# A change to a kernel

A Trainium2 kernel in raw Bass. Each change is traced through the code before it is run; then its result is given, and at the end why.

## The inputs

The reference program's inputs, by name, type and shape:

~~~text
x: float32 [3125, 128]
src: int32 [100000]
dst: int32 [100000]
edge_weight: float32 [100000]
edge_weight_n2: float32 [100000]
edge_weight1: float32 [100000, 1]
L0_gnn_W0: float32 [128, 128]
L0_gnn_b0: float32 [128]
L0_gnn_W1: float32 [128, 128]
L0_gnn_b1: float32 [128]
L0_gnn_W2: float32 [128, 128]
L0_gnn_b2: float32 [128]
L1_gnn_kernel: float32 [128, 128]
L1_gnn_kernel_attention: float32 [256, 1]
L2_gnn_Wq: float32 [128, 128]
L2_gnn_Wk: float32 [128, 128]
L2_gnn_We: float32 [1, 128]
L2_gnn_Wv: float32 [128, 128]
L2_gnn_Wo: float32 [128, 128]
L2_gnn_bo: float32 [128]
L2_gnn_g1: float32 [128]
L2_gnn_b1: float32 [128]
L2_gnn_W1: float32 [128, 256]
L2_gnn_bf1: float32 [256]
L2_gnn_W2: float32 [256, 128]
L2_gnn_bf2: float32 [128]
L2_gnn_g2: float32 [128]
L2_gnn_b2: float32 [128]
L3_gnn_decay_lam: float32 [1]
~~~

## The kernel

This version passes the check below. Parts that the changes do not touch are left out, as marked.

~~~python
import math
from contextlib import ExitStack, contextmanager
import concourse.bass as bass
from concourse import mybir
F32 = mybir.dt.float32
BF16 = mybir.dt.bfloat16
FP16 = mybir.dt.float16
I32 = mybir.dt.int32
ALU = mybir.AluOpType
ACT = mybir.ActivationFunctionType
AX_X = mybir.AxisListType.X
P = 128
N = 3125
D = 128
E = 100000
NB = -(-N // P)
NP = NB * P
# ... lines 18 to 20 left out
NG = 100
# ... lines 22 to 24 left out
MAX_ROUNDS = -(-N // W) + 1
BLK = 16
NBK = -(-N // BLK)
HB = NBK // 2
# ... lines 29 to 38 left out
STREAM = [(c, min(CW, N - c)) for c in range(0, NP, CW)]
HS = 5
NSL = NB // HS
CH = 400
NC = NP // CH
# ... lines 44 to 53 left out
def gnn(nc, x, src, dst, edge_weight, edge_weight_n2, edge_weight1, W0, b0, W1, b1, W2, b2, k1, ka,
# ... lines 55 to 57 left out
    def sb(name, shape, dt=F32):
        return stacks[-1].enter_context(nc.sbuf_tensor(name, shape, dt))
# ... lines 60 to 66 left out
    def sem(name):
        live.append(nc.alloc_semaphore(name=name))
        return live[-1]
# ... lines 70 to 77 left out
    def ahead(eng, *sems):
        for s in sems:
            eng.sem_inc(s, 1)
    V = nc.vector
    with ctx:
# ... lines 83 to 91 left out
        rel = sb("dst_rel", [P, NG, TILES])
        relc = sb("dst_rel_round", [P, NG, TILES])
# ... lines 94 to 99 left out
        LO = sb("blk_src_lo", [P, TB, NBK])
# ... lines 101 to 107 left out
        epst = sb("epst", [P, 1])
# ... lines 109 to 121 left out
        big_ps = ctx.enter_context(nc.psum_tensor("psum", [P, 8, 512], F32))
        ps = [big_ps[:, i, :] for i in range(8)]
        def reg_rounds(eng):
            return eng.value_load(rounds_i[0:1, 0:1], min_val=1, max_val=MAX_ROUNDS)
        def reg_general(eng):
# ... lines 127 to 133 stand in the diff
                    nc.tensor.matmul(ps[c][:, 0:CH], centre_w[:], chunk(XT, c), start=True, stop=True).then_inc(mm, 1)
                pe.wait_ge(pos, 1)
                for b in range(NB):
                    pe.wait_ge(sqd, (b * P + P - 1) // CH + 1)
                    last = nc.tensor.matmul(ps[0][:, b:b + 1], SQ[:, b * P:(b + 1) * P], mean_w[:, 0:1], start=True, stop=True)
                last.then_inc(var, 1)
                pe.wait_ge(pos, NC)
                pe.wait_ge(std, 1)
            def act_part(act):
# ... lines 143 to 152 stand in the diff
                V.reciprocal(RS[:], RS[:]).then_inc(inv, 1)
            return pe_part, act_part, dve_part, pos, inv
        def spread(bank, col, c):
            c0, w = CHUNKS[c]
            for j in range(w // P):
# ... lines 158 to 163 left out
        H0T, RS0 = sb("l0_hT", [P, NP]), sb("l0_inv_std", [P, NB])
        HR = sb("l0_h_rows", [P, 2, NB, D])
        DC, SC, MASK = (sb(f"l0_{s}", [P, NB]) for s in ("dinv", "row_scale", "has_degree"))
        WC = sb("blk_w", [P, TB, NBK])
        outer = stage()
        outer.__enter__()
        DL = sb("blk_dl", [P, TB, NBK])
        with stage():
            HI = sb("blk_hi", [P, TB, NBK])
# ... lines 173 to 175 left out
            j16 = sb("j16", [HB, 2])
            before = sb("before_block", [SROWS, NBK])
            qf, qi = sb("row_of_block", [HB, 2]), sb("row_of_block_i", [HB, 2], I32)
            grow = sb("search_rows", [HB, 2, SRL], I32)
            glt = sb("search_less", [HB, 2, SRL])
            gcnt = sb("search_count", [HB, 2])
            ptrf, ptri = sb("block_ptr", [HB, 2]), sb("block_ptr_i", [HB, 2], I32)
            c_dst, c_src = sb("c_dst", [HB, 2, CAP], I32), sb("c_src", [HB, 2, CAP], I32)
            c_w, c_n, c_w3 = sb("c_w", [HB, 2, CAP]), sb("c_n", [HB, 2, CAP]), sb("c_w3", [HB, 2, CAP])
            c_dl, c_hi, c_lo = sb("c_dl", [HB, 2, CAP]), sb("c_hi", [HB, 2, CAP]), sb("c_lo", [HB, 2, CAP])
# ... lines 186 to 192 stand in the diff
            r_dst, r_src, r_max = (HR[0:NR, 1, :, :].rearrange("p b d -> p (b d)")[:, i * GE:(i + 1) * GE] for i in range(3))
            b2c = sb("row_min_max", [NR, 2])
            xrows = HR[:, 0, :, :]
            names = (["pad_dst", "pad_src", "pad_attr", "pad_x", "iota16", "j16", "ones", "ident0", "ident", "iota400", "mean", "eps"]
                     + [f"win{i}" for i in range(6 * TB)] + ["pad_rel", "pad_srcI", "pad_attr2", "pad_base"])
            at = {n: i + 1 for i, n in enumerate(names)}
            made = sem("constants_made")
# ... lines 200 to 206 stand in the diff
            b_pe, b_cp = sem("bases_transposed"), sem("bases_ready")
# ... lines 208 to 214 stand in the diff
            def block_group(r, a, h):
                return [r[:, h, t * P:(t + 1) * P] for t in range(TB)], HB, a[:, :, h * HB:(h + 1) * HB], TB
            groups = [block_group(r, a, h) for r, a in ((c_w, WC), (c_lo, LO), (c_hi, HI), (c_dl, DL), (c_w3, W3C)) for h in range(2)]
            n_blk = len(groups)
# ... lines 219 to 230 stand in the diff
                        sp.dma_start(row[0:NR - 2, :], a[0:most].rearrange("(g e) -> g e", e=GE)).then_inc(rows_ld, 16)
                    sp.wait_ge(made, at["pad_attr"])
                    for row, a in arrays:
                        sp.dma_start(row[NR - 2:NR - 1, :], a[most:full].rearrange("(g e) -> g e", g=1)).then_inc(rows_ld, 16)
                        sp.dma_start(row[NR - 1:NR, 0:REST], a[full:E].rearrange("(g e) -> g e", g=1)).then_inc(rows_ld, 16)
                    for i, w_ in enumerate([W0, W1, W2, Wo, Wq, Wk, Wv]):
# ... lines 237 to 242 left out
                def _(pool):
# ... lines 244 to 247 left out
                    pool.wait_ge(made, at["pad_attr"])
                    G.memset(xrows[:, NB - 1, :], 0.0).then_inc(made, 1)
                    G.iota(iota16[:], [[BLK, NBK]], base=0, channel_multiplier=0, allow_small_or_imprecise_dtypes=True).then_inc(made, 1)
                    G.iota(j16[:], [[BLK * HB, 2]], base=0, channel_multiplier=BLK, allow_small_or_imprecise_dtypes=True).then_inc(made, 1)
                    G.memset(ones[:], 1.0).then_inc(made, 1)
                    G.memset(ident[:], 0.0).then_inc(made, 1)
                    pool.wait_ge(made, at["ident0"])
# ... lines 255 to 262 left out
                    pool.wait_ge(made, at["win9"])
                    for t in range(TB):
                        G.memset(wlo[96:HB, 1, t:t + 1], float(WIN_LAST2[t][0])).then_inc(made, 1)
                        G.memset(whi[96:HB, 1, t:t + 1], float(sum(WIN_LAST2[t]))).then_inc(made, 1)
                    pool.wait_ge(made, at["win19"])
                    for t in range(TB):
                        for tab, bound in ((wlo, WIN_LAST1[t][0]), (whi, sum(WIN_LAST1[t]))):
                            G.affine_select(out=tab[96:HB, 1, t:t + 1], in_=tab[96:HB, 1, t:t + 1], compare_op=ALU.not_equal,
                                            fill=float(bound), base=-1, pattern=[[0, 1]], channel_multiplier=1).then_inc(made, 1)
                    pool.wait_ge(made, at["win29"])
                    pool.wait_ge(srch, 4)
# ... lines 274 to 276 left out
                    pool.wait_ge(srch, 9)
                    for arr, rows, got in ((dst, c_dst, blk_g[0]), (src, c_src, blk_g[1]), (edge_weight, c_w, blk_g[2]),
                                           (edge_weight_n2, c_n, blk_g[3])):
# ... lines 280 to 282 left out
                    G.memset(rel[:, NR:NG, :], float(E)).then_inc(made, 1)
                    G.memset(srcI[:, NR:NG, :], 0).then_inc(made, 1)
                    G.memset(attr[:, NR:NG, :], 0.0).then_inc(made, 1)
                    pool.wait_ge(made, at["pad_attr2"])
                    G.memset(base0[:, NR:NG], 0.0).then_inc(made, 1)
                def copies(eng, copy, done, mine):
                    for i in mine:
                        parts, rows, to, n = groups[i]
                        eng.wait_ge(t_pe, i + 1)
# ... lines 292 to 316 stand in the diff
                    dve.wait_ge(made, at["mean"])
                    V.tensor_tensor(centre_w[:], ident[:], mean_w[:], ALU.subtract).then_inc(wx, 1)
                    dve.wait_ge(fst_ld, 16)
                    V.tensor_copy(first_f[:], first_i[:]).then_inc(srch, 1)
                    dve.wait_ge(srch, 1)
                    dve.wait_ge(made, at["j16"])
                    V.tensor_scalar(before[:], iota16[0:SROWS, :], first_f[:], None, ALU.is_gt).then_inc(srch, 1)
                    dve.wait_ge(srch_pe, 1)
                    V.tensor_scalar(qf[:], ps[7][0:HB, 0:2], -1.0, 0.0, ALU.add, ALU.max).then_inc(srch, 1)
                    dve.wait_ge(srch, 3)
                    V.tensor_copy(qi[:], qf[:]).then_inc(srch, 1)
                    dve.wait_ge(srch_g, 32)
                    for h in range(2):
                        V.tensor_scalar(glt[:, h, :], grow[:, h, :], j16[:, h:h + 1], None, ALU.is_lt).then_inc(srch, 1)
                    dve.wait_ge(srch, 6)
                    V.tensor_reduce(gcnt[:], glt[:], AX_X, ALU.add).then_inc(srch, 1)
                    dve.wait_ge(srch, 7)
                    V.scalar_tensor_tensor(out=ptrf[:], in0=qf[:], scalar=float(SRL), in1=gcnt[:], op0=ALU.mult, op1=ALU.add).then_inc(srch, 1)
                    dve.wait_ge(srch, 8)
                    V.tensor_scalar(ptri[:], ptrf[:], float(E - CAP), None, ALU.min).then_inc(srch, 1)
# ... lines 337 to 340 left out
                    dve.wait_ge(blk_g[0], 32)
                    for h in range(2):
                        V.tensor_scalar(c_dl[:, h, :], c_dst[:, h, :], j16[:, h:h + 1], None, ALU.subtract).then_inc(csteps, 1)
                    dve.wait_ge(blk_g[1], 32)
                    V.tensor_scalar(c_loi[:], c_src[:], P - 1, None, ALU.bitwise_and).then_inc(csteps, 1)
                    V.tensor_scalar(c_hii[:], c_src[:], 7, None, ALU.arith_shift_right).then_inc(csteps, 1)
                    dve.wait_ge(csteps, 4)
                    V.tensor_copy(c_hi[:], c_hii[:]).then_inc(csteps, 1)
                    V.tensor_copy(c_lo[:], c_loi[:]).then_inc(csteps, 1)
                    dve.wait_ge(blk_g[3], 32)
                    dve.wait_ge(cexp, 1)
                    V.tensor_tensor(c_w3[:], c_w3[:], c_n[:], ALU.mult).then_inc(csteps, 1)
                    dve.wait_ge(made, at["win29"])
                    v = lambda a: a[:].rearrange("p h (t e) -> p (h t) e", t=TB)
# ... lines 355 to 376 stand in the diff
                    dve.wait_ge(rsteps, 1)
                    V.tensor_reduce(b2c[:, 0:1], r_dst[:], AX_X, ALU.min).then_inc(rsteps, 1)
                    V.scalar_tensor_tensor(out=r_max[:], in0=r_dst[:], scalar=float(NP), in1=r_dst[:], op0=ALU.is_lt, op1=ALU.mult).then_inc(rsteps, 1)
                    dve.wait_ge(rsteps, 4)
                    V.tensor_reduce(b2c[:, 1:2], r_max[:], AX_X, ALU.max).then_inc(rsteps, 1)
                    V.tensor_scalar(r_dst[:], r_dst[:], b2c[:, 0:1], None, ALU.subtract).then_inc(rsteps, 1)
                    copies(dve, V.tensor_copy, t_dve, range(n_blk + 1, len(groups), 2))
# ... lines 384 to 387 left out
                    V.tensor_tensor(basef[:, 0:NR], basef[:, 0:NR], base0[:, 0:NR], ALU.subtract).then_inc(b_cp, 1)
                    dve.wait_ge(b_cp, 3)
                    V.tensor_reduce(stat[0:1, 0:1], basef[:, 0:NR], AX_X, ALU.max).then_inc(b_cp, 1)
# ... lines 391 to 403 left out
                    V.tensor_scalar(weB[:], weB[:], 1.0 / DH ** 0.5, None, ALU.mult).then_inc(wx, 1)
                    dve.wait_ge(wx, 2)
                    V.tensor_tensor(wk, wk, weB[:], ALU.mult).then_inc(wx, 1)
                    V.tensor_copy(ident16[:], ident[:]).then_inc(wx, 1)
# ... lines 408 to 412 left out
                def _(pe):
                    pe.wait_ge(srch, 2)
                    pe.wait_ge(made, at["ones"])
                    for h in range(2):
                        last = nc.tensor.matmul(ps[7][0:HB, h:h + 1], before[:, h * HB:(h + 1) * HB], ones[0:SROWS, 0:1], start=True, stop=True)
                    last.then_inc(srch_pe, 1)
                    pe.wait_ge(made, at["ident"])
                    pe.wait_ge(x_ld, 48)
                    for i, b in enumerate(range(0, NB, 4)):
                        if i >= 3:
                            pe.wait_ge(x_cp, i - 2)
# ... lines 424 to 432 stand in the diff
                            last = nc.tensor.transpose(ps[i % 4][:, t * rows:(t + 1) * rows], part, ident[0:rows, 0:rows])
# ... lines 434 to 447 stand in the diff
                    pe.wait_ge(rsteps, 5)
                    nc.tensor.transpose(ps[7][0:1, 0:NR], b2c[:, 0:1], ident[0:NR, 0:NR])
# ... lines 450 to 456 stand in the diff
            retire()
        def first_rows(name, row_banks, banks_free):
            steps, root, made, by_act, by_dve = (
                sem(f"{name}_{s}") for s in ("steps", "root", "rows_made", "rows_by_act", "rows_by_dve"))
            n = len(CHUNKS)
            OWN = HR[:, 1, :, :]
            def pe_rows(pe):
                for c, (c0, w) in enumerate(CHUNKS):
                    if c == n - 3:
                        banks_free(pe)
                    for j in range(w // P):
                        last = nc.tensor.matmul(row_banks[c][:, j * P:(j + 1) * P], H0T[:, c0 + j * P:c0 + (j + 1) * P], wW[0], start=True, stop=True)
                    last.then_inc(made, 1)
                pe.wait_ge(by_act, n - n // 2)
                pe.wait_ge(by_dve, n // 2)
            def act_part(act):
# ... lines 473 to 475 left out
                for c, (c0, w) in enumerate(CHUNKS):
                    if c % 2 == 0:
                        act.wait_ge(made, c + 1)
                        for j in range(w // P):
                            b = c0 // P + j
                            last = nc.scalar.activation(HR[:, 0, b, :], row_banks[c][:, j * P:(j + 1) * P], ACT.Copy, scale=SC[:, b:b + 1])
                        last.then_inc(by_act, 1)
            def dve_part(dve):
                V.tensor_tensor(OWN, DINV[:].rearrange("p (b e) -> p b e", e=P), ident[:, None, :].to_broadcast([P, NB, P]), ALU.mult).then_inc(steps, 1)
                dve.wait_ge(steps, 1)
                V.tensor_reduce(SC[:], OWN, AX_X, ALU.add).then_inc(steps, 1)
# ... lines 487 to 494 left out
                V.tensor_tensor(SC[:], DC[:], RS0[:], ALU.mult).then_inc(steps, 1)
                dve.wait_ge(steps, 7)
                for c, (c0, w) in enumerate(CHUNKS):
# ... lines 498 to 505 left out
        def build(name, weights, dense, counting):
            SL, AHEAD = 3, 2
            with stage():
# ... lines 509 to 534 left out
                def cols(j):
                    o = 0
                    for t, (a, n) in enumerate(windows(j)):
# ... lines 538 to 544 left out
                with nc.Block() as block:
# ... lines 546 to 613 left out
                    def _(act):
                        def weigh(j):
                            act.wait_ge(s_lb, j + 1)
                            for t in range(TB):
                                last = nc.scalar.activation(LW[:, j % SL, t, :], LB[:, j % SL, t, :], ACT.Copy, scale=weights[:, t, j:j + 1])
# ... lines 619 to 621 left out
                        for j in range(NBK):
# ... lines 623 to 628 left out
                            at = j % 16 * BLK
                            nc.scalar.copy(AS[:, g % 2, :, at:at + BLK], A_PS[q][:, 0:BLK * NB].rearrange("p (d h) -> p h d", h=NB)).then_inc(s_ev, 1)
                            if counting:
                                if j % 8 == 0 and b >= 2:
                                    act.wait_ge(s_cst[b % 2], 16 * (b // 2))
                                at = j % 8 * BLK
                                nc.scalar.copy(CS[:, b % 2, :, at:at + BLK], C_PS[q][:, 0:BLK * NB].rearrange("p (d h) -> p h d", h=NB)).then_inc(s_cev, 1)
# ... lines 636 to 669 left out
        def round_setup(dve, sems, r):
            upd, opened = sems
            v = r * 3
            V.tensor_scalar(relc[:], relc[:], float(W), None, ALU.subtract).then_inc(upd, 1)
# ... lines 674 to 677 left out
            dve.sem_inc(opened, 1)
        def round_reset(dve, reset):
            V.tensor_scalar(relc[:], rel[:], float(W), None, ALU.add).then_inc(reset, 1)
            V.tensor_scalar(basef[:], base0[:], float(W), None, ALU.subtract).then_inc(reset, 1)
            dve.wait_ge(reset, 2)
        def general(name, dense, decayed, degrees, load_first=None, sp_loaded=None):
# ... lines 684 to 706 left out
            if degrees:
                fr_rows, fr_act, fr_dve = first_rows("again", [ps[i] for i in (6, 4, 5, 3, 0, 1, 2)], lambda pe: None)
                g_again, g_loaded = sem(f"{name}_again"), sem(f"{name}_loaded")
# ... lines 710 to 714 left out
            def sp_part(sp):
# ... lines 716 to 724 left out
                with sp.If(R > 1), sp.Fori(0, R - 1) as r:
                    with sp.Fori(0, NG) as g:
                        n = r * NG + g
                        sp.wait_ge(opened, r + 1)
                        sp.sem_inc(g_go, 1)
                        b = sp.value_load(basei[0:1, bass.ds(g, 1)], min_val=0, max_val=LAST)
                        sp.wait_ge(g_free, n + 1)
                        sp.sem_inc(g_go, 1)
                        sp.dma_start(ST[:, :, :], dense[:, :, bass.ds(b, W)]).then_inc(g_ld, 16)
                        sp.wait_ge(f_add, n * NB + NB + 1)
                        sp.sem_inc(g_go, 1)
                        sp.dma_start(dense[:, :, bass.ds(b, W)], ST[:, :, :]).then_inc(g_st, 16)
                        sp.wait_ge(g_st, n * 16 + 16)
                        sp.sem_inc(g_free, 1)
                with sp.If(R > 1):
                    if degrees:
                        load_first(sp, g_loaded)
                    sp.sem_inc(over, 1)
            def act_part(act):
                R = reg_general(act)
                with act.If(R > 1):
                    act.wait_ge(g_wld, 96)
                    nc.scalar.activation(GP[:, 1, :, :], GW[:], ACT.Exp, scale=lam[:]).then_inc(g_exp, 1)
                    if degrees:
                        act.wait_ge(g_again, 1)
                        fr_act(act)
                    act.wait_ge(over, 1)
            def dve_part(dve):
# ... lines 753 to 767 left out
                with dve.If(R > 1), dve.Fori(0, R - 1) as r:
                    round_setup(dve, [upd, opened], r)
                    with dve.Fori(0, NG) as g:
                        n = r * NG + g
                        tiles = lambda a: a.rearrange("p g t -> p (g t)")
                        at = bass.ds(g, 1)
                        shape = [P, TILES, W]
                        V.tensor_tensor(OHD[:], iota64[:, None, :].to_broadcast(shape),
                                        tiles(relc[:, at, :])[:, :, None].to_broadcast(shape), ALU.is_equal).then_inc(f_eq, 1)
                        dve.wait_ge(f_eq, n + 1)
                        V.tensor_tensor(OHW[:], OHD[:], tiles(GW[:, at, :])[:, :, None].to_broadcast(shape), ALU.mult).then_inc(f_oh, 1)
                        V.tensor_tensor(LOH[:], iota400[:, None, 0:P].to_broadcast([P, TILES, P]),
                                        tiles(GP[:, 0, at, :])[:, :, None].to_broadcast([P, TILES, P]), ALU.is_equal).then_inc(f_oh, 1)
                        dve.wait_ge(f_oh, n * 2 + 2)
                        if degrees:
                            b = dve.value_load(basei[0:1, at], min_val=0, max_val=LAST)
# ... lines 784 to 791 left out
                        for h in range(NB):
                            V.tensor_scalar(M8[:, h % 2, :], tiles(GP[:, 1, at, :]), float(h), None, ALU.is_equal).then_inc(f_m8, 1)
                            dve.wait_ge(f_m8, n * NB + h + 1)
                            if h >= 2:
                                dve.wait_ge(f_mm, n * NB + h - 1)
                            V.tensor_tensor(OHH[:, h % 2, :, :], OHW[:], M8[:, h % 2, :, None].to_broadcast(shape), ALU.mult).then_inc(f_hh, 1)
                            if h:
                                add(h - 1)
                        add(NB - 1)
                with dve.If(R > 1):
                    if degrees:
                        dve.sem_inc(g_again, 1)
                        fr_dve(dve)
                    dve.wait_ge(over, 1)
            def pe_part(pe):
                R = reg_general(pe)
                with pe.If(R > 1), pe.Fori(0, R - 1) as r:
                    with pe.Fori(0, NG) as g:
                        n = r * NG + g
                        pe.wait_ge(f_oh, n * 2 + 2)
# ... lines 812 to 825 left out
                with pe.If(R > 1):
                    if degrees:
                        pe.wait_ge(g_again, 1)
# ... lines 829 to 831 left out
        with stage():
            HT = H0T
# ... lines 834 to 851 left out
            sp_pe, sp_act = (sem(f"deg_{s}") for s in ("spread", "copied"))
# ... lines 853 to 855 left out
            with nc.Block() as block:
# ... lines 857 to 867 left out
                def _(pe):
                    def rows(l, c):
# ... lines 870 to 876 left out
                        for j in range(w // P):
                            last = nc.tensor.matmul(ps[4 + i % 4][:, j * P:(j + 1) * P], HT[:, c0 + j * P:c0 + (j + 1) * P], wW[l], start=True, stop=True)
# ... lines 879 to 881 left out
                    for l in range(3):
                        for c, (c0, w) in enumerate(STREAM):
# ... lines 884 to 911 left out
                def _(act):
                    def rows(l, c):
# ... lines 914 to 916 left out
                        for j in range(w // P):
                            b = c0 // P + j
                            last = nc.scalar.activation(HR[:, l % 2, b, :], ps[4 + i % 4][:, j * P:(j + 1) * P], ACT.Copy,
# ... lines 920 to 922 left out
                    for c, (c0, w) in enumerate(CHUNKS):
                        act.wait_ge(sp_pe, c + 1)
                        nc.scalar.copy(DINV[:, c0:c0 + w], ps[4 + c % 4][:, 0:w]).then_inc(sp_act, 1)
# ... lines 926 to 929 left out
                def _(dve):
                    g_dve(dve)
                    dve.wait_ge(sp_act, NCH)
                    for l in range(3):
                        bias = vec[:, B0 + l:B0 + l + 1]
                        for c, (c0, w) in enumerate(STREAM):
# ... lines 936 to 941 left out
                            if l < 2:
                                V.tensor_scalar(HT[:, col], t, bias, 0.0, ALU.add, ALU.max).then_inc(l_h, 1)
# ... lines 944 to 947 left out
        with stage():
# ... lines 949 to 951 left out
            with stage():
                HT, SQ = sb("l1_hT", [P, NP]), sb("l1_squares", [P, NP])
                RS, A1C = sb("l1_inv_std", [P, NB]), sb("l1_src_attn_col", [P, NB])
                c_pe, c_act, c_dve, _, inv = centre("ln1", HT, SQ, RS)
                a_mm, a_cpa, a_cpd, a_col, a_sp, a_spa, a_spd = (
                    sem(f"attn_{s}") for s in ("multiplied", "copied_act", "copied_dve", "column", "spread", "spread_act", "spread_dve"))
                X = D + 2
                threes = [(b, min(3, NB - b)) for b in range(0, NB, 3)]
                NCH = len(CHUNKS)
                with nc.Block() as block:
                    @block.tensor
                    def _(pe):
                        c_pe(pe)
                        for i, (b, m) in enumerate(threes):
                            if i >= 8:
                                pe.wait_ge(a_cpa if i % 2 else a_cpd, (i - 8) // 2 + 1)
                            for j in range(m):
                                last = nc.tensor.matmul(ps[i % 8][:, j * X:(j + 1) * X], HT[:, (b + j) * P:(b + j + 1) * P], k1x[:], start=True, stop=True)
# ... lines 970 to 974 left out
                    def _(act):
                        c_act(act)
                        act.wait_ge(inv, 1)
                        for i, (b, m) in enumerate(threes):
                            if i % 2:
                                act.wait_ge(a_mm, i + 1)
                                for j in range(m):
                                    last = nc.scalar.activation(HR1[:, b + j, :], ps[i % 8][:, j * X:(j + 1) * X], ACT.Copy, scale=RS[:, b + j:b + j + 1])
                                last.then_inc(a_cpa, 1)
                        for c, (c0, w) in enumerate(CHUNKS):
                            if c % 2:
                                act.wait_ge(a_sp, c + 1)
                                nc.scalar.copy(A1B[:, c0:c0 + w], ps[c][:, 0:w]).then_inc(a_spa, 1)
# ... lines 988 to 1007 left out
            with stage():
# ... lines 1009 to 1024 left out
                with nc.Block() as block:
# ... lines 1026 to 1037 left out
                    def _(act):
# ... lines 1039 to 1047 left out
                        for k in range(4, 8):
                            nc.scalar.copy(OACC[:, 3 * k:3 * k + 3, 0:D + 1], three(k)).then_inc(d_out, 1)
                    @block.vector
                    def _(dve):
# ... lines 1052 to 1068 left out
                        for bank, at, lo, hi in place(NB - 1):
                            V.tensor_copy(OACC[:, NB - 1, lo:hi], ps[bank][:, at:at + hi - lo]).then_inc(d_out, 1)
# ... lines 1071 to 1115 left out
            def s_sp(sp):
                R = reg_general(sp)
                with sp.If(R > 1), sp.Fori(0, R - 1) as r:
                    with sp.Fori(0, G_PAIRS) as i:
                        n = r * G_PAIRS + i
                        sp.wait_ge(opened, r + 1)
                        sp.sem_inc(win_go, 1)
                        for s in range(2):
                            sp.wait_ge(s_gp[s], n + 1)
                            sp.sem_inc(win_go, 1)
# ... lines 1126 to 1128 left out
            def s_act(act):
# ... lines 1130 to 1132 left out
                with act.If(R > 1), act.Fori(0, R - 1) as r:
                    with act.Fori(0, G_PAIRS) as i:
                        n = r * G_PAIRS + i
                        act.wait_ge(opened, r + 1)
                        def stage(s):
                            act.wait_ge(s_gp[s], n + 1)
                            g = bass.ds(4 * i + 2 * s, 2)
                            nc.scalar.copy(st_src[:, s, :].rearrange("p (g t) -> p g t", g=2), srcF[:, g, :]).then_inc(s_st[s], 1)
                            nc.scalar.copy(st_rel[:, s, :].rearrange("p (g t) -> p g t", g=2), relc[:, g, :]).then_inc(s_rel[s], 1)
                            act.wait_ge(s_win[s], 32 * n + 32)
                            nc.scalar.activation(st_a2[:, s:s + 1], hwin[:, s, D + 1:D + 2], ACT.Copy, scale=0.2).then_inc(s_st[s], 1)
# ... lines 1144 to 1161 left out
            def s_dve(dve):
# ... lines 1163 to 1217 left out
                with dve.If(R > 1):
                    V.tensor_copy(relc[:, 0:1, :], rel[:, 0:1, :]).then_inc(s_over, 1)
# ... lines 1220 to 1292 left out
        with stage():
            HT = sb("l2_hT", [P, NP])
# ... lines 1295 to 1298 left out
            with stage():
# ... lines 1300 to 1309 left out
                QR = EXM.rearrange("p a q t d -> p (a q t d)")[:, 0:NP]
                RS = sb("l2_inv_std", [P, NB])
                c_pe, c_act, c_dve, _, inv = centre("ln2", HT, QR, RS)
                QR = QR.rearrange("p (b d) -> p b d", d=D)
# ... lines 1314 to 1336 left out
                with nc.Block() as block:
# ... lines 1338 to 1382 left out
                    def _(act):
                        def turned(g):
# ... lines 1385 to 1387 left out
                            nc.scalar.copy(OHT[:, g % 2, :, :], T_PS[:, :].rearrange("p (t e) -> p t e", t=4)).then_inc(a_oht, 1)
# ... lines 1389 to 1404 left out
                        def columns(j):
                            m, at = j // 8, j % 8 * BLK
# ... lines 1407 to 1411 left out
                            nc.scalar.copy(BAS[:, m % 2, :, at:at + BLK], B_PS[j % 2][:, 0:BLK * NB].rearrange("p (d h) -> p h d", h=NB)).then_inc(b_ev, 1)
                        c_act(act)
                        act.wait_ge(inv, 1)
                        for i in range(1, 2 * NB, 2):
                            act.wait_ge(q_mm, i + 1)
                            to, n = rows(i)
                            nc.scalar.activation(to, ps[i % 8][:, 0:n], ACT.Copy, scale=RS[:, i % NB:i % NB + 1]).then_inc(q_ca, 1)
                        act.wait_ge(q_ht, 2)
                        nc.scalar.copy(IOTA[:, 0:BLK * NB], iota400[:, 0:BLK * NB]).then_inc(a_iota, 1)
# ... lines 1421 to 1435 left out
                    def _(dve):
                        def onehots(g):
# ... lines 1438 to 1440 left out
                            V.tensor_tensor(OH[:, g % 3, :, :], IOTA[:, None, 0:W].to_broadcast(shape),
                                            rel[:, g, :, None].to_broadcast(shape), ALU.is_equal).then_inc(a_oh, 1)
# ... lines 1443 to 1470 left out
                        for i in range(0, 2 * NB, 2):
                            dve.wait_ge(q_mm, i + 1)
                            to, n = rows(i)
                            V.tensor_scalar(to, ps[i % 8][:, 0:n], RS[:, i % NB:i % NB + 1], None, ALU.mult).then_inc(q_cd, 1)
                        for c, (c0, w) in enumerate(CHUNKS):
                            dve.wait_ge(q_sp, c + 1)
                            V.tensor_tensor(HT[:, c0:c0 + w], HT[:, c0:c0 + w], ps[c][:, 0:w], ALU.mult).then_inc(q_ht, 1)
                        dve.wait_ge(a_iota, 1)
                        onehots(0)
                        for g in range(NR):
# ... lines 1481 to 1492 left out
                            V.tensor_reduce(SC[:, q, 0, :], PR[:].rearrange("p t (h d) -> p (t h) d", d=DH), AX_X, ALU.add).then_inc(a_sc, 1)
# ... lines 1494 to 1512 left out
                    def _(pe):
# ... lines 1514 to 1551 left out
                        for i in range(2 * NB):
# ... lines 1553 to 1556 left out
                            nc.tensor.matmul(ps[i % 8][:, 0:rows(i)[1]], HT[:, b * P:(b + 1) * P], part, start=True, stop=True).then_inc(q_mm, 1)
# ... lines 1558 to 1560 left out
                        for c in range(NCH):
                            spread(ps[c], RS, c).then_inc(q_sp, 1)
# ... lines 1563 to 1596 left out
            def w_sp(sp):
                R = reg_rounds(sp)
                with sp.If(R > 1):
                    sp.wait_ge(q_clr, 1)
                    sp.sem_inc(qwin_go, 1)
                with sp.If(R > 1), sp.Fori(0, R - 1) as r:
                    with sp.Fori(0, NI4) as i:
                        n = r * NI4 + i
                        sp.wait_ge(opened2, r + 1)
                        sp.sem_inc(qwin_go, 1)
                        for k in range(SL):
# ... lines 1608 to 1611 left out
                            if k < SL - 1:
                                sp.sem_inc(qwin_go, 1)
            def w_pool(pool):
                R = reg_rounds(pool)
                with pool.If(R > 1), pool.Fori(0, R - 1) as r:
                    with pool.Fori(0, NI4) as i:
                        n = r * NI4 + i
                        for k in range(SL):
                            pool.wait_ge(s_fin[k], n + 1)
                            pool.sem_inc(kv_go, 1)
                            nc.gpsimd.tensor_copy(idx[:, k, :], srcI[:, bass.ds(SL * i + k, 1), :]).then_inc(s_idx[k], 1)
                            pool.wait_ge(s_idx[k], n + 1)
                            pool.sem_inc(kv_go, 1)
# ... lines 1625 to 1629 left out
            def w_act(act):
# ... lines 1631 to 1633 left out
                with act.If(R > 1), act.Fori(0, R - 1) as r:
                    with act.Fori(0, NI4) as i:
                        n = r * NI4 + i
                        def onehot_t(k):
# ... lines 1638 to 1640 left out
                            nc.scalar.copy(OHTR[:, q, :, :], ps[q][:, :].rearrange("p (t e) -> p t e", t=4)).then_inc(s_oht[q], 1)
# ... lines 1642 to 1660 left out
            def w_dve(dve):
                R = reg_rounds(dve)
                with dve.If(R > 1):
                    ahead(dve, *s_msg, *s_ev)
                    V.tensor_copy(relc[:], rel[:]).then_inc(reset2, 1)
# ... lines 1666 to 1668 left out
                with dve.If(R > 1), dve.Fori(0, R - 1) as r:
                    round_setup(dve, [upd2, opened2], r)
                    with dve.Fori(0, NI4) as i:
                        n = r * NI4 + i
                        def messages(k):
# ... lines 1674 to 1682 left out
                            nc.vector.tensor_reduce(SCR[:, q, 0, :], PRR[:, :, :].rearrange("p t (h d) -> p (t h) d", d=DH),
                                                    AX_X, ALU.add).then_inc(s_pr[q], 1)
# ... lines 1685 to 1714 left out
                with dve.If(R > 1):
                    V.tensor_copy(relc[:, 0:1, :], rel[:, 0:1, :]).then_inc(w_over, 1)
# ... lines 1717 to 1768 left out
            with nc.Block() as block:
# ... lines 1770 to 1833 left out
                def _(act):
# ... lines 1835 to 1840 left out
                    def sums(q, c, made):
                        act.wait_ge(made, c + 1)
                        nc.scalar.activation(JUNK[:, valid(c)], TMP[:, valid(c)], ACT.Copy, accum_out=SUMS[:, q, c:c + 1]).then_inc(n_sum[q], 1)
# ... lines 1844 to 1922 left out
        with stage():
            HT = sb("l3_hT", [P, NP])
            RING = 6
            HR = sb("l3_h_rows", [P, NB, D])
            RG = sb("l3_dense_in", [P, RING, HS, CW])
            OUT = sb("l3_out_rows", [P, NB, D])
            RS = sb("l3_inv_std", [P, NB])
            c_pe, c_act, c_dve, _, inv = centre("ln3", HT, OUT[:].rearrange("p b d -> p (b d)"), RS)
# ... lines 1931 to 2031 left out
~~~

## The check

Each version is built for the chip and then run in the instruction-level simulator with its race detector on. The run must end, and the outputs must be finite and agree with the reference within bounds. A version can fail by a data race, a semaphore race, a deadlock, NaN or inf, wrong values, a read of memory that it has not written, or a refusal by the build. The simulator fills memory that was never written with NaN and refuses most reads of bytes that still belong to an earlier tile. The race detector takes semaphore waits and drains, with what follows from them, as order. Queue order serves between TensorE's matmuls and transposes, except in the row-tile case below; on another engine it does not order a compute instruction's write after an earlier compute instruction's read, whatever the distance. It also counts as data races, when nothing orders them, two engines on one PSUM bank and 32-partition quadrant, reads included; two matmuls from different row tiles of one tiling mode into one bank and quadrant; and two Pool instructions in which different Q7 cores both read or both write the same 16 partitions, the cores being counted from each operand's start partition. A wait on an engine's compute instruction covers its earlier compute instructions. Most reads of SBUF or PSUM bytes last written under another tensor's name are refused, padding included.

## Change 1, to the kernel above

~~~diff
--- before.py
+++ after.py
@@ -127,7 +127,7 @@
             return eng.value_load(rounds_i[0:1, 2:3], min_val=1, max_val=MAX_ROUNDS + 1)
         def chunk(t, c):
             return t[:, c * CH:(c + 1) * CH]
-        def centre(name, HT, SQ, RS):
+        def centre(name, HT, SQ, RS, by_act=False):
             mm, sqd, pos, var, std, inv = (sem(f"{name}_{s}") for s in ("centred", "squared", "positive", "var", "std", "inv"))
             def pe_part(pe):
                 for c in range(NC):
@@ -143,10 +143,12 @@
                 for c in range(NC):
                     act.wait_ge(mm, c + 1)
                     nc.scalar.activation(chunk(SQ, c), ps[c][:, 0:CH], ACT.Square).then_inc(sqd, 1)
+                    if by_act:
+                        nc.scalar.activation(chunk(HT, c), ps[c][:, 0:CH], ACT.Relu).then_inc(pos, 1)
                 act.wait_ge(var, 1)
                 nc.scalar.activation(RS[:], ps[0][:, 0:NB], ACT.Sqrt, bias=epst[:]).then_inc(std, 1)
             def dve_part(dve):
-                for c in range(NC):
+                for c in () if by_act else range(NC):
                     dve.wait_ge(sqd, c + 1)
                     V.tensor_scalar(chunk(HT, c), ps[c][:, 0:CH], 0.0, None, ALU.max).then_inc(pos, 1)
                 dve.wait_ge(std, 1)
@@ -186,7 +188,7 @@
             c_hii, c_loi = sb("c_hi_i", [HB, 2, CAP], I32), sb("c_lo_i", [HB, 2, CAP], I32)
             wlo, whi = sb("win_lo", [HB, 2, TB]), sb("win_hi", [HB, 2, TB])
             cov, cov2 = sb("covered", [HB, 2, CAP]), sb("covered2", [HB, 2, CAP])
-            covs = sb("covered_sum", [HB, 1])
+            covs, cov_a = sb("covered_sum", [HB, 1]), sb("covered_sums", [HB, 2])
             miss = sb("uncovered", [P, 2])
             dstrow, srcrow = sb("dst_row", [NR, GE], I32), sb("src_row", [NR, GE], I32)
             r_at = sb("attr_row", [NR, GE])
@@ -200,7 +202,7 @@
             fst_ld, rows_ld, x_ld, w_ld, v_ld = (sem(f"{n}_loaded") for n in ("firsts", "rows", "x", "weights", "vectors"))
             srch, srch_pe, srch_g = sem("search_steps"), sem("search_counted"), sem("search_gathered")
             blk_g = [sem(f"block_{n}_gathered") for n in ("dst", "src", "w", "n")]
-            csteps, cexp, cov_pe = sem("block_rows_steps"), sem("block_decay"), sem("coverage_summed")
+            csteps, cexp, cov_s, cov_pe = sem("block_rows_steps"), sem("block_decay"), sem("coverage_rows"), sem("coverage_summed")
             rsteps, lsteps = sem("row_steps"), sem("lam_steps")
             t_pe, t_act, t_dve = sem("transposed"), sem("copied_act"), sem("copied_dve")
             x_pe, x_cp = sem("x_transposed"), sem("x_copied")
@@ -208,7 +210,7 @@
             wx, keys = sem("weights_scaled"), sem("key_steps")
             k_pe, k_cp = sem("kernel_turned"), sem("kernel_copied")
             k1T = sb("k1_turned", [P, P])
-            c_pe, c_act, c_dve, _, _ = centre("ln0", H0T, xrows.rearrange("p b d -> p (b d)"), RS0)
+            c_pe, c_act, c_dve, _, _ = centre("ln0", H0T, xrows.rearrange("p b d -> p (b d)"), RS0, by_act=True)
             def rows_group(r, a, h):
                 return ([r[:, (4 * h + t) * P:(4 * h + t + 1) * P] for t in range(4)], NR,
                         a[:, 0:NR, 4 * h:4 * h + 4].rearrange("p g t -> p t g"), 4)
@@ -219,12 +221,17 @@
             groups += [rows_group(r_at, attr, 0), rows_group(r_at, attr, 1),
                        rows_group(r_src, srcI, 0), rows_group(r_src, srcI, 1),
                        rows_group(r_dst, rel, 0), rows_group(r_dst, rel, 1)]
+            def copied(i):
+                if i < n_blk:
+                    return t_act, i + 1
+                return (t_dve, (i - n_blk) // 2 + 1) if i % 2 else (t_act, n_blk + (i - n_blk) // 2 + 1)
             ready = [(blk_g[2], 32), (csteps, 6), (csteps, 5), (csteps, 2), (csteps, 7), (rows_ld, 144), (rsteps, 2), (rsteps, 6)]
             with nc.Block() as block:
                 @block.sync
                 def _(sp):
                     with nc.allow_non_contiguous_dma(reason="the first target of each row"):
                         sp.dma_start(first_i[:, :], dst.rearrange("(r e) -> r e", e=SRL)[:, 0:1]).then_inc(fst_ld, 16)
+                    sp.wait_ge(blk_g[3], 32)
                     full, most = (NR - 1) * GE, (NR - 2) * GE
                     arrays = ((dstrow, dst), (srcrow, src), (r_at, edge_weight1.rearrange("e c -> (e c)")))
                     for row, a in arrays:
@@ -292,25 +299,29 @@
                         copy(to, ps[i % 4][:, 0:n * rows].rearrange("p (t g) -> p t g", t=n)).then_inc(done, 1)
                 @block.scalar
                 def _(act):
+                    for a, z in ((0, NB // 2), (NB // 2, NB - 1)):
+                        act.dma_start(xrows[:, a:z, :], x[a * P:z * P, :].rearrange("(b p) d -> p b d", p=P)).then_inc(x_ld, 16)
+                    act.wait_ge(made, at["pad_x"])
+                    act.dma_start(xrows[0:N - (NB - 1) * P, NB - 1, :], x[(NB - 1) * P:N, :]).then_inc(x_ld, 16)
                     with nc.allow_non_contiguous_dma(reason="vectors of one value a partition"):
                         act.dma_start(lam[:, :], decay_lam.rearrange("(a b) -> a b", a=1).to_broadcast([P, 1])).then_inc(v_ld, 16)
                         act.dma_start(kaT[:, :], ka.rearrange("(c p) o -> p (c o)", p=P)).then_inc(v_ld, 16)
                         vs = [b0, b1, b2, bo, g1, bb1, bf1[0:P], bf1[P:2 * P], bf2, g2, bb2]
                         for i, v_ in enumerate(vs):
                             act.dma_start(vec[:, i:i + 1], v_.rearrange("(p o) -> p o", o=1)).then_inc(v_ld, 16)
-                    act.wait_ge(made, at["pad_x"])
-                    for a, z in ((0, NB // 2), (NB // 2, NB - 1)):
-                        act.dma_start(xrows[:, a:z, :], x[a * P:z * P, :].rearrange("(b p) d -> p b d", p=P)).then_inc(x_ld, 16)
-                    act.dma_start(xrows[0:N - (NB - 1) * P, NB - 1, :], x[(NB - 1) * P:N, :]).then_inc(x_ld, 16)
                     for i, b in enumerate(range(0, NB, 4)):
                         m = min(4, NB - b)
                         act.wait_ge(x_pe, i + 1)
                         nc.scalar.copy(XT[:, b * P:(b + m) * P], ps[4 + i % 3][:, 0:m * P]).then_inc(x_cp, 1)
+                    c_act(act)
                     act.wait_ge(lsteps, 2)
                     act.wait_ge(blk_g[2], 32)
                     nc.scalar.activation(c_w3[:, :, :], c_w[:, :, :], ACT.Exp, scale=lam[0:HB, :]).then_inc(cexp, 1)
-                    copies(act, nc.scalar.copy, t_act, range(0, n_blk, 2))
-                    c_act(act)
+                    copies(act, nc.scalar.copy, t_act, range(8))
+                    for i, a in enumerate((cov, cov2)):
+                        act.wait_ge(csteps, 8 + i)
+                        nc.scalar.activation(a[:], a[:], ACT.Copy, accum_out=cov_a[:, i:i + 1]).then_inc(cov_s, 1)
+                    copies(act, nc.scalar.copy, t_act, range(8, n_blk))
                     copies(act, nc.scalar.copy, t_act, range(n_blk, len(groups), 2))
                 @block.vector
                 def _(dve):
@@ -355,22 +366,18 @@
                     wide = lambda a: a[:].rearrange("p h t -> p (h t)")[:, :, None].to_broadcast([HB, 2 * TB, P])
                     V.tensor_tensor(v(cov), v(c_dl), wide(wlo), ALU.is_ge).then_inc(csteps, 1)
                     V.tensor_tensor(v(cov2), v(c_dl), wide(whi), ALU.is_ge).then_inc(csteps, 1)
-                    dve.wait_ge(csteps, 9)
-                    V.tensor_tensor(cov[:], cov[:], cov2[:], ALU.subtract).then_inc(csteps, 1)
-                    dve.wait_ge(csteps, 10)
-                    V.tensor_reduce(covs[:], cov[:].rearrange("p h e -> p (h e)"), AX_X, ALU.add).then_inc(csteps, 1)
-                    copies(dve, V.tensor_copy, t_dve, range(1, n_blk, 2))
+                    c_dve(dve)
+                    dve.wait_ge(cov_s, 2)
+                    V.tensor_tensor(covs[:], cov_a[:, 0:1], cov_a[:, 1:2], ALU.subtract).then_inc(csteps, 1)
                     dve.wait_ge(cov_pe, 1)
                     V.tensor_scalar(miss[:, 0:1], ps[7][:, 2:3], E - 0.5, None, ALU.is_lt).then_inc(keys, 1)
                     dve.wait_ge(keys, 1)
                     V.tensor_scalar(miss[:, 1:2], miss[:, 0:1], 1e6, None, ALU.mult).then_inc(keys, 1)
                     dve.wait_ge(keys, 2)
-                    dve.wait_ge(t_act, n_blk // 2)
-                    dve.wait_ge(t_dve, n_blk // 2)
+                    dve.wait_ge(t_act, n_blk)
                     V.tensor_scalar(DL[:], DL[:], miss[:, 1:2], None, ALU.add).then_inc(keys, 1)
                     dve.wait_ge(keys, 3)
                     V.scalar_tensor_tensor(out=KEY[:], in0=DL[:], scalar=float(NB), in1=HI[:], op0=ALU.mult, op1=ALU.add).then_inc(keys, 1)
-                    c_dve(dve)
                     dve.wait_ge(rows_ld, 16 * 9)
                     V.tensor_copy(r_dst[:], dstrow[:]).then_inc(rsteps, 1)
                     V.tensor_copy(r_src[:], srcrow[:]).then_inc(rsteps, 1)
@@ -424,9 +431,13 @@
                         for j in range(min(4, NB - b)):
                             last = nc.tensor.transpose(ps[4 + i % 3][:, j * P:(j + 1) * P], xrows[:, b + j, :], ident[:])
                         last.then_inc(x_pe, 1)
+                    pe.wait_ge(x_cp, -(-NB // 4))
+                    pe.wait_ge(srch, 3)
+                    pe.wait_ge(wx, 1)
+                    c_pe(pe)
                     def turn(i):
                         if i >= 4:
-                            pe.wait_ge(t_dve if i % 2 else t_act, (i - 4) // 2 + 1)
+                            pe.wait_ge(*copied(i - 4))
                         pe.wait_ge(*ready[i // 2])
                         parts, rows, to, n = groups[i]
                         for t, part in enumerate(parts):
@@ -434,14 +445,8 @@
                         last.then_inc(t_pe, 1)
                     for i in range(n_blk):
                         turn(i)
-                    pe.wait_ge(csteps, 11)
+                    pe.wait_ge(csteps, 10)
                     nc.tensor.matmul(ps[7][:, 2:3], ones[0:HB, :], covs[:], start=True, stop=True).then_inc(cov_pe, 1)
-                    pe.wait_ge(t_act, n_blk // 2)
-                    pe.wait_ge(t_dve, n_blk // 2)
-                    pe.wait_ge(x_cp, -(-NB // 4))
-                    pe.wait_ge(keys, 1)
-                    pe.wait_ge(wx, 1)
-                    c_pe(pe)
                     for i in range(n_blk, len(groups)):
                         turn(i)
                     pe.wait_ge(keys, 1)
@@ -450,7 +455,7 @@
                     nc.tensor.transpose(ps[7][0:1, P:P + NR], b2c[:, 1:2], ident[0:NR, 0:NR]).then_inc(b_pe, 1)
                     pe.wait_ge(w_ld, 16 * 11)
                     pe.wait_ge(v_ld, 16 * 13)
-                    pe.wait_ge(t_dve, len(groups) // 2)
+                    pe.wait_ge(*copied(len(groups) - 1))
                     nc.tensor.transpose(ps[3][:, 0:P], k1x[:, 0:D], ident[:]).then_inc(k_pe, 1)
                     pe.wait_ge(k_cp, 1)
                     nc.tensor.matmul(ps[3][:, P:P + 2], k1T[:], kaT[:, 0:2], start=True, stop=True).then_inc(k_pe, 1)
~~~

### Trace

1. The diff, hunk by hunk.
- `centre` gets `by_act`. When it is set, ACT issues `Relu` from `ps[c]` into `chunk(HT, c)` with `pos`, and the DVE loop is empty.
- `cov_a` [HB, 2] and semaphore `cov_s` are new. ln0 uses `by_act=True`.
- `copied(i)` is new. SP waits `blk_g[3]` 32 before the row loads.
- ACT: the x loads come first, `c_act` follows the x copies, block copies are all on ACT, and two accumulating Copies run over `cov` and `cov2`.
- DVE: `c_dve` moves earlier, `covs` comes from `cov_a`, and DVE's block copies are gone.
- PE: `c_pe` moves ahead of the turns, the csteps wait goes from 11 to 10, and the last wait is `copied(len(groups) - 1)`.

2. Sizes: NB = 25, NP = 3200, CH = 400, NC = 8, NBK = 196, HB = 98, n_blk = 10, len(groups) = 16. `centre` uses all eight banks.

3. Banks in `centre`. For c = 0, PE writes `ps[0]` and ACT waits `mm` 1, then issues Square and Relu. Both are reads of `ps[0]` on ACT. PE waits `pos` 1 before writing `ps[0][:, 0:1]`; that wait covers Square 0 as an earlier ACT instruction. For c = 7, `sqd` and `pos` both reach 8. The mean matmul for b = 24 waits `sqd` (24*128+127)//400+1 = 8. ACT meanwhile reads banks 1 to 7 and PE writes bank 0. PE ends with `pos` 8 and `std` 1, so the turns into banks 0 to 3 start after all ACT reads. This closes.

4. Are banks 4 to 7 free at `c_pe`? Banks 4 to 6 hold x transposes; `x_cp` 7 is awaited. Bank 7 holds the search counts, read by the `qf` instruction, whose increment makes `srch` 3, and PE waits `srch` 3. Squares go into `xrows` only after `mm` 1, issued by PE after its x transposes, so the reads of `xrows` are covered. `centre_w` is covered by `wx` 1.

5. x loads before `pad_x`. The first two DMAs fill blocks 0 to 11 and 12 to 23; the Pool memset touches block 24 only. The third DMA follows `act.wait_ge(made, at["pad_x"])`. `x_ld` totals 48, the value PE waits for. No overlap.

6. Does SP's new wait close a cycle? `blk_g[3]` needs Pool past `srch` 9, which needs `fst_ld` (issued before the wait), `srch_pe` and `srch_g`. PE gives `srch_pe` after `ones` and `srch` 2. None of the printed steps up to there needs a row load. `lam` arrives from ACT's queue, behind only the `pad_x` wait. Lines 337 to 340 are left out; nothing printed suggests a need for SP's rows there. No deadlock shown.

7. Counters. `csteps`: c_dl 1, 2; ints 3, 4; copies 5, 6; w3 7; cov 8; cov2 9; covs 10. ACT awaits 8 and 9 after copying groups 0 to 7; turns 0 to 7 need at most csteps 6. Turns 8 and 9 need csteps 7, which needs `cexp`, issued before those copies. `covs` follows `cov_s` 2, and PE's 10 matches. The Copies in place have identical input and output, with a [98, 1] accumulator column each.

8. `copied`. Turn 4 waits `t_act` 1, turn 9 waits `t_act` 6, turn 13 waits `t_act` 10, turn 14 waits copied(10) = `t_act` 11, turn 15 waits copied(11) = `t_dve` 1. DVE copies 11, 13, 15, so the last wait, `t_dve` 3, is reachable and frees bank 3. `DL` and `HI` are covered by `t_act` 10 before DVE adds `miss`.

9. Constants of `centre`, now read earlier. `mean_w` is made number 11; DVE waits `made` at "mean" before `centre_w`, and PE waits `wx` 1, so `mean_w` is covered. `epst` is read by `nc.scalar.activation(RS[:], ps[0][:, 0:NB], ACT.Sqrt, bias=epst[:])`. Its writer is Pool's constant "eps". Numbering `names`: pad_dst 1, pad_src 2, pad_attr 3, pad_x 4, iota16 5, j16 6, ones 7, ident0 8, ident 9, iota400 10, mean 11, eps 12, win0 13.

10. Which wait carries `made` 12 to that Sqrt? ACT itself has waited only for `pad_x` (4), `x_pe`, `mm` and `var`. PE, behind `mm` and `var`, has waited for `srch` 2, `ones` (7), `ident` (9), `x_ld` 48, `x_cp`, `srch` 3, `wx` 1, `sqd` and `pos`. DVE, behind `srch` 3 and `wx` 1, has waited for `mean` (11), `fst_ld`, `j16` (6) and `srch_pe`. The largest Pool progress among these is 11. The memset itself is in left-out lines 255 to 262, but its place after mean is fixed by `names`.

11. Could another edge bring it? In the version before, `c_act` stood after `act.wait_ge(blk_g[2], 32)`; Pool issues those gathers after `pool.wait_ge(made, at["win29"])`, so that wait carried eps. `c_act` now stands before that line and before `lsteps`. DVE's own wait for `win29` comes after its `srch` steps, and nothing in ln0's `mm`, `sqd`, `pos` or `var` depends on it, since the DVE loop is empty. The printed ACT block and the printed path of PE hold no further wait. Pool is likely far ahead in time, but ACT and Pool have separate instruction streams which, as the Trainium skill's architecture page says, synchronize only through semaphores. The read of `epst` against Pool's write stays unordered.

12. Weighing. Banks, counters, x loads and the SP wait hold. The moved Sqrt lost the only wait that ordered the eps constant, on every schedule. Since Pool probably writes it early, values would be right and the race detector should report it. The remaining doubt is an unprinted writer of `epst`. The forecast is a data race on `epst`.

Verdict before the run: it fails with a data race (chance of passing: 9 in 100).

### Result

The version failed with a data race.

~~~text
RaceCondition: Single-core race (core 0)
READ(epst) without proper synchronization with prior op WRITE(epst) which is Pool instruction #17, but this READ is only synchronized with Pool instructions through #16.
Prior Instruction I-92 :  PL Memset out=[dt.float32@epst_set:[[1, 128], [1, 1]]] mode=Const constant=925353388  update:S[constants_made]++1
Current Instruction I-231 : ACT Activation wait:S[ln0_var]>=1 out=[dt.float32@l0_inv_std_set:[[25, 128], [1, 25]]] in=[dt.float32@psum_set:[[4096, 128], [1, 25]], dt.float32@epst_set:[[1, 128], [1, 1]], 1, 0] func=ActivationFunctionType.Sqrt  update:S[ln0_std]++1
~~~

## Trying a fix

Steps 9 to 11 found this fault. The message's ACT I-231, waiting `ln0_var` 1, is the Sqrt with `bias=epst[:]`; Pool #17, I-92, is its memset, while ACT's order reaches only #16. ACT needs `made` at "eps", 12, before `c_act(act)`.

~~~diff
--- before.py
+++ after.py
@@ -314,4 +314,5 @@
                         act.wait_ge(x_pe, i + 1)
                         nc.scalar.copy(XT[:, b * P:(b + m) * P], ps[4 + i % 3][:, 0:m * P]).then_inc(x_cp, 1)
+                    act.wait_ge(made, at["eps"])
                     c_act(act)
                     act.wait_ge(lsteps, 2)
~~~

The wait makes ACT hold until Pool's twelfth counted constant, which is the memset of `epst`, so the Sqrt is ordered after it. Pool's later increments of `made` follow the twelve counted ones, so no semaphore race should arise. Pool needs nothing from `c_act` to get there in the printed lines, and DVE already depends on constant 11. The remaining risk is a second fault in the reordered copies or in left-out lines that the first race hid. Chance of passing: 85 in 100.

The patched version passed the check.

The run confirms that ordering ACT after the eps memset removes the race and that nothing else fails in the simulator; the patched version was not run on a chip. The patch cures the fault. The wait also holds the eight Squares and Relus, which do not read `epst`. A wait for `made` at "eps" on PE, ahead of `c_pe(pe)`, would reach the Sqrt through `ln0_var` as well.

## Why change 1 failed

The deciding rule is in the check's terms, where semaphore waits and drains make order and a likely head start makes none.

Before the change more than one path protected the read. ACT's own wait for `blk_g[2]` 32 is the one the trace found. PE's `c_pe(pe)` also stood behind block turns that wait for it, and the change moved it ahead of them too. ACT's own block copies, which wait `t_pe` of those turns, stood before `c_act(act)` as well and now come after it.

A chip could read `epst` before it is written and spoil the inverse deviations, although Pool's head start makes that unlikely.

The trace in hindsight. The forecast was right, and steps 9 to 11 decided it. Step 12 is false where it says that the Sqrt lost "the only wait that ordered the eps constant": before the change `mm` and `var` carried it too, so the race needed `c_pe` to move as well. The result settles step 12's doubt about "an unprinted writer of `epst`": the only writer the message names is the Pool memset. Step 9 took the memset's place from `names`, its lines being left out; the message's two Pool counts, one apart, agree. Step 6 rested partly on unprinted lines 337 to 340; the patched version keeps SP's new wait and ends, so no deadlock lies there in simulation. The arrangements of steps 3 to 8 stand unchanged in the patched version, which passed.

To carry over. When a block is moved ahead of waits on its engine, or on an engine that it waits for, list every constant it reads, including a bias operand, and recount the highest value of the constants' semaphore that the remaining waits reach, directly or through other engines.
